# A change to a kernel

A Trainium2 kernel in raw Bass. Each change is traced through the code before it is run; then its result is given, and at the end why.

## The inputs

The reference program's inputs, by name, type and shape:

~~~text
x: float32 [10000, 128]
adj: float32 [10000, 10000]
L0_gnn_item_feat: float32 [10000, 128]
L0_gnn_W_item: float32 [128, 128]
L0_gnn_b_item: float32 [128]
L0_gnn_W_user: float32 [128, 128]
L0_gnn_b_user: float32 [128]
L1_gnn_W: float32 [128, 128]
L1_gnn_a: float32 [256, 1]
~~~

## The kernel

This version passes the check below. Parts that the changes do not touch are left out, as marked.

~~~python
from contextlib import ExitStack
import concourse.bass as bass
from concourse import mybir
ALU = mybir.AluOpType
ACT = mybir.ActivationFunctionType
F32 = mybir.dt.float32
U8 = mybir.dt.uint8
U32 = mybir.dt.uint32
AX_X = mybir.AxisListType.X
P = 128
D = 128
Q = 32
A = P // Q
IB = 512
TPB = IB // P
SB = 2 * IB
SPC = 8
LN_EPS = 1e-5
SLOPE = 0.2
F_CAP = 75.0
LEAST = 1e-37
LOWEST = -3.0e38
def resnorm_two_graph_layers(nc, x, adj, item, w_item, b_item, w_user, b_user, w_att, a_att, out):
    N = x.shape[0]
    NB = N // IB
    TAIL = N - NB * IB
    TG = -(-TAIL // Q)
    TW = TG * Q
    STEPS = -(-N // P)
    WIN = STEPS * Q
    BASE = [0, WIN, 2 * WIN, N - WIN]
    DUP = 3 * WIN - BASE[3]
    NC = -(-STEPS // SPC)
    LS = STEPS - (NC - 1) * SPC
    NP = NB * IB + IB
    HC = NC // 2
    RAW = 5
    HG = IB // Q // 2
    PW = 2 * SPC * Q
    UPB = NC
    HALVES = 2 * NC
    NK = (NB + 1) // 2
    KW = IB + TAIL
    TZ = D + 2
    OD = D + 1
    SG = 4
    SGROUPS = -(-STEPS // SG)
    S1 = 64
    WB = IB // 4
    assert NC % 2 == 0 and NB % 2 == 1 and UPB % RAW == 0 and 0 < DUP < P and TG > HG and NK == NC
    assert TAIL == 2 * P + 16 and S1 % SG == 0 and BASE[3] + S1 * Q <= NB * IB
    def steps_of(c):
        return SPC if c < NC - 1 else LS
    with ExitStack() as ctx:
        def sb(name, shape, dt=F32):
            return ctx.enter_context(nc.sbuf_tensor(name, shape, dt))
        def sem(name):
            return ctx.enter_context(nc.semaphore(name))
        mask_dram = nc.dram_tensor("mask_scratch", [NB + 1, P, NC * WB], U32, kind="Internal").ap()
        x1_dram = nc.dram_tensor("x1_scratch", [NP, D], F32, kind="Internal").ap()
        t_dram = nc.dram_tensor("t_scratch", [1, NP], F32, kind="Internal").ap()
        s_dram = nc.dram_tensor("s_scratch", [1, NP], F32, kind="Internal").ap()
# ... lines 63 to 66 left out
        sums, quot, relu_p, exp_n, x1_in = (area_h[:, 2 * uw + i * SB:2 * uw + (i + 1) * SB] for i in range(5))
# ... lines 68 to 82 left out
        item_in = area_p[:, 0:3 * SPC * D].rearrange("p (b s d) -> p b s d", b=3, d=D)
        item_t = area_p[:, 3 * SPC * D:5 * SPC * D].rearrange("p (b w) -> p b w", b=2)
        area_s = sb("area_s", [P, 4, IB])
        x_in = area_s[:, 0, :].rearrange("p (t d) -> p t d", d=D)
        x_t, yz = area_s[:, 1, :], area_s[:, 2, :]
        x1_rows = area_s[:, 3, :].rearrange("p (t d) -> p t d", d=D)
        o_out = area_s[:, 0:2, :].rearrange("p b (t d) -> p (b t) d", d=D)
        bit_of = sb("bit_of", [P, SPC], U32)
        bit_inv = sb("bit_inv", [P, STEPS])
        table_warm = sb("table_warm", [P, 1])
        z_right = sb("z_right", [P, TZ])
        ident = z_right[:, 0:P]
        ones = sb("ones", [P, P])
        drop_last = sb("drop_last", [P, P])
        w_in = sb("w_in", [P, 3, D])
        w_t = sb("w_t", [P, 3, D])
        a_cols = sb("a_cols", [P, 2])
        w_ts = sb("w_ts", [P, 2])
        w_fin = sb("w_fin", [P, OD])
        b_item_row = sb("b_item_row", [P, D])
        b_user_col = sb("b_user_col", [P, 1])
        eps_col = sb("eps_col", [P, 1])
        x1_acc = sb("x1_acc", [P, IB])
        x_mean = sb("x_mean", [P, P])
        wh_mean = sb("wh_mean", [P, D])
        ts_col = sb("ts_col", [P, 2, TPB])
        ts_row = sb("ts_row", [2 * TPB, P])
        t_max = sb("t_max", [P, NB + 2])
        t_part = sb("t_part", [P, 1])
        t_top = sb("t_top", [1, 1])
        shift = sb("shift", [P, 4])
        t_blocks = sb("t_blocks", [P, 3 * Q])
        t_cols = sb("t_cols", [P, 3 * Q])
        a_col = sb("a_col", [P, STEPS])
        ab_col = sb("ab_col", [P, STEPS])
        c_col = sb("c_col", [P, STEPS])
        den = sb("den", [P, 5, 2 * TPB])
        stats = sb("stats", [P, 2 * TPB, 6])
        mv = sb("mv", [P, 2 * TPB, 2])
        std_o = sb("std_o", [P, 2 * TPB])
        rstd_o = sb("rstd_o", [P, 2 * TPB])
        mean_r = sb("mean_r", [P, 2 * TPB])
        banks = [ctx.enter_context(nc.psum_tensor(f"bank{i}", [P, IB], F32)) for i in range(8)]
        acc1 = banks[0:2]
        ps_x, ps_z, ps_tst = banks[2], banks[3:5], banks[5]
        item_banks = (banks[4:6], banks[2:4])
        h_banks = (banks[0:2], banks[6:8])
        ps_setup = banks[6:8]
        acc2 = (banks[0:2], banks[2:4])
        ps_out = banks[4:7]
        ps_top = banks[7]
        weights_loaded = sem("weights_loaded")
        constants_made = sem("constants_made")
        weights_turned = sem("weights_turned")
        weights_turned_sb = sem("weights_turned_sb")
        wa_product = sem("wa_product")
        wa_sb = sem("wa_sb")
        setup_products = sem("setup_products")
        z_right_made = sem("z_right_made")
        item_loaded = [sem(f"item_loaded{i}") for i in range(3)]
        item_turned = sem("item_turned")
# ... lines 144 to 192 left out
        mask_loaded = [sem("mask_loaded0"), sem("mask_loaded1")]
        mask_unpacked = sem("mask_unpacked")
        weights_made = sem("weights_made")
        step_contracted = sem("step_contracted")
        sums_sb = sem("sums_sb")
        out_product = sem("out_product")
        den_sb = sem("den_sb")
        den_steps = sem("den_steps")
        quotients = sem("quotients")
        relu_halves = sem("relu_halves")
        exp_done = sem("exp_done")
        elu_done = sem("elu_done")
        x1_loaded = sem("x1_loaded")
        residual2_added = sem("residual2_added")
        norm2_stats = sem("norm2_stats")
        norm2_moments = sem("norm2_moments")
        norm2_deviations = sem("norm2_deviations")
        norm2_steps = sem("norm2_steps")
        rows_ready = sem("rows_ready")
        rows_stored = sem("rows_stored")
        block = ctx.enter_context(nc.Block())
        def blocks(eng, body):
            body(0, 0, IB, True)
            body(1, 1, IB, False)
            body(2, 0, IB, False)
            with eng.Fori(3, NB - 1, 2) as k:
                body(k, 1, IB, False)
                body(k + 1, 0, IB, False)
            body(NB, 1, TW, False)
        def super_blocks(eng, body):
            body(0, 0, SB, True)
            body(1, 1, SB, False)
            with eng.Fori(1, NK // 2 - 1) as half:
                body(2 * half, 0, SB, False)
                body(2 * half + 1, 1, SB, False)
            body(NK - 2, 0, SB, False)
            body(NK - 1, 1, KW, False)
        def is_first(k):
            return isinstance(k, int) and k == 0
        def tiles_of(width):
            return [(t, min(P, width - t * P)) for t in range(-(-width // P))]
        def load_adjacency(eng, k, u, width, quarters):
            pair, half, slot = u // 2, u % 2, u % RAW
            cols = PW if pair < HC - 1 else (SPC + LS) * Q
            if u >= RAW:
                v = u - RAW
                eng.wait_ge(half_turned, k * HALVES + 4 * (v // 2) + v % 2 + 3)
            elif not is_first(k):
                v = u + UPB - RAW
                eng.wait_ge(half_turned, (k - 1) * HALVES + 4 * (v // 2) + v % 2 + 3)
            for a in quarters:
                lo = BASE[a] + pair * PW
                if half == 0 or width == IB:
                    src = adj[bass.ds(k * IB + half * HG * Q, HG * Q), lo:lo + cols].rearrange("(g i) w -> i g w", i=Q)
                    dst = raw[a * Q:(a + 1) * Q, slot, :, 0:cols]
                else:
                    rows = TAIL - HG * Q
                    src = adj[N - rows:N, lo:lo + cols]
                    dst = raw[a * Q:a * Q + rows, slot, 0, 0:cols]
                eng.dma_start(dst, src).then_inc(adj_loaded[slot], 16)
        def load_item(eng, c, quarters):
            if c >= 3:
                eng.wait_ge(item_turned, c - 2)
            for a in quarters:
                rows = item[BASE[a] + c * SPC * Q:BASE[a] + (c * SPC + steps_of(c)) * Q, :]
                eng.dma_start(item_in[a * Q:(a + 1) * Q, c % 3, 0:steps_of(c), :],
                              rows.rearrange("(s j) d -> j s d", j=Q)).then_inc(item_loaded[c % 3], 16)
        @block.sync
        def _(sp):
# ... lines 262 to 268 left out
            def load_x(k, width):
                if not is_first(k):
                    sp.wait_ge(x_turned, k)
                if width == IB:
                    rows = x[bass.ds(k * IB, IB), :].rearrange("(t p) d -> p t d", p=P)
                    for t in (0, TPB // 2):
                        sp.dma_start(x_in[:, t:t + TPB // 2, :], rows[:, t:t + TPB // 2, :]).then_inc(x_loaded, 16)
                else:
                    full = TAIL // P
                    sp.dma_start(x_in[:, 0:full, :], x[NB * IB:NB * IB + full * P, :].rearrange("(t p) d -> p t d", p=P)).then_inc(x_loaded, 16)
                    sp.dma_start(x_in[0:TAIL - full * P, full, :], x[NB * IB + full * P:N, :]).then_inc(x_loaded, 16)
            for c in range(1, NC):
                load_item(sp, c, (0, 1))
# ... lines 282 to 288 left out
            def block_loads(k, par, width, first):
                for u in range(UPB):
                    if first and u < RAW:
                        continue
                    if u == 0:
                        load_x(k, width)
                    load_adjacency(sp, k, u, width, (0, 1))
            blocks(sp, block_loads)
            def load_mask(k, par):
                for half in range(2):
                    src = mask_dram[bass.ds(2 * k + half, 1), :, :].rearrange("o p (c w) -> (o p) c w", w=WB)
                    sp.dma_start(packed_in[:, par, :, half * WB:(half + 1) * WB], src).then_inc(mask_loaded[par], 16)
            def load_x1(k):
                if not is_first(k):
                    sp.wait_ge(residual2_added, k)
                sp.dma_start(x1_in.rearrange("p (t d) -> p t d", d=D),
                             x1_dram[bass.ds(k * SB, SB), :].rearrange("(t p) d -> p t d", p=P)).then_inc(x1_loaded, 16)
# ... lines 306 to 315 left out
            def load_right(part):
                lo, hi = ((0, S1 // 2), (S1 // 2, S1), (S1, STEPS))[part]
                for a in range(A):
                    rows = x1_dram[BASE[a] + lo * Q:BASE[a] + hi * Q, :]
                    sp.dma_start(awh[a * Q:(a + 1) * Q, lo:hi, :], rows.rearrange("(s j) d -> j s d", j=Q)).then_inc(awh_loaded[part], 16)
            last = NB * HALVES
            sp.wait_ge(h_ready, NC)
# ... lines 323 to 332 left out
            sp.wait_ge(half_turned, last + 2 * 8)
            sp.dma_start(f_row[:, 0:SB], s_dram[:, 0:SB].to_broadcast([P, SB])).then_inc(s_loaded[0], 16)
            load_right(1)
            sp.wait_ge(chunk_contracted, NC * (NB + 1))
# ... lines 337 to 342 left out
            sp.wait_ge(s_stored_dram, 16 * (NB + 1))
            sp.dma_start(f_row[:, SB:NP], s_dram[:, SB:NP].to_broadcast([P, NP - SB])).then_inc(s_loaded[1], 16)
            for half in range(2):
                sp.wait_ge(masks_stored[half], 16 * (NB + 1))
            def layer2(k, par, width, first):
                if not (isinstance(k, int) and k >= NK - 1):
                    if not (isinstance(k, int) and k >= NK - 2):
                        sp.wait_ge(mask_unpacked, (k + 1) * NC)
                        load_mask(k + 2, par)
                    load_x1(k + 1)
            super_blocks(sp, layer2)
        @block.gpsimd
        def _(pool):
            nc.gpsimd.memset(ones[:, :], 1.0).then_inc(constants_made, 1)
            nc.gpsimd.memset(ident, 0.0).then_inc(constants_made, 1)
            pool.wait_ge(constants_made, 2)
            nc.gpsimd.affine_select(out=ident, in_=ident, compare_op=ALU.not_equal, fill=1.0, base=0,
                                    pattern=[[-1, P]], channel_multiplier=1).then_inc(constants_made, 1)
            for n in range(SPC):
                bit = 1 << (SPC - 1 - n)
                nc.gpsimd.memset(bit_of.bitcast(U8)[:, 4 * n:4 * n + 4], bit)
                last = nc.gpsimd.memset(bit_inv[:, n:STEPS:SPC], 1.0 / bit)
            last.then_inc(constants_made, 1)
            nc.gpsimd.memset(eps_col[:, :], LN_EPS)
            nc.gpsimd.memset(x1_acc[:, :], 0.0)
            nc.gpsimd.memset(t_blocks[:, :], 0.0)
            nc.gpsimd.memset(t_max[:, :], LOWEST).then_inc(constants_made, 1)
            pool.wait_ge(constants_made, 4)
            nc.gpsimd.affine_select(out=drop_last[:, :], in_=ident, compare_op=ALU.not_equal, fill=-1.0, base=1 - P,
                                    pattern=[[0, P]], channel_multiplier=1).then_inc(constants_made, 1)
            pool.wait_ge(constants_made, 6)
            nc.gpsimd.affine_select(out=drop_last[:, :], in_=drop_last[:, :], compare_op=ALU.not_equal, fill=0.0, base=2 - 2 * P,
                                    pattern=[[1, P]], channel_multiplier=1).then_inc(constants_made, 1)
            whole = DUP // Q
            pool.wait_ge(constants_made, 7)
            nc.gpsimd.memset(bit_inv[3 * Q:P, 0:whole], 0.0).then_inc(constants_made, 1)
            pool.wait_ge(constants_made, 8)
            nc.gpsimd.memset(bit_inv[3 * Q:3 * Q + DUP % Q, whole:whole + 1], 0.0).then_inc(constants_made, 1)
            pool.wait_ge(constants_made, 9)
            pool.wait_ge(h_ready, 1)
            nc.gpsimd.memset(h[3 * Q:P, 0:whole, :], 0.0).then_inc(h_cleared, 1)
            pool.wait_ge(h_cleared, 1)
            nc.gpsimd.memset(h[3 * Q:3 * Q + DUP % Q, whole:whole + 1, :], 0.0).then_inc(h_cleared, 1)
        @block.tensor
        def _(pe):
            def item_transposes(c):
                pe.wait_ge(item_loaded[c % 3], 16 * A * (c // 3 + 1))
                if c == 1:
                    pe.wait_ge(wa_sb, 1)
                if c >= 2:
                    pe.wait_ge(item_turned_sb, c - 1)
                for s in range(steps_of(c)):
                    mm = nc.tensor.transpose(item_banks[c % 2][s // 4][:, (s % 4) * P:(s % 4 + 1) * P], item_in[:, c % 3, s, :], ident)
                mm.then_inc(item_turned, 1)
            def h_products(c):
                pe.wait_ge(item_turned_sb, c + 1)
                if c >= 2:
                    pe.wait_ge(h_ready, c - 1)
                for s in range(steps_of(c)):
                    mm = nc.tensor.matmul(h_banks[c % 2][s // 4][:, (s % 4) * D:(s % 4 + 1) * D],
                                          item_t[:, c % 2, s * P:(s + 1) * P], w_t[:, 0, :], start=True, stop=True)
                mm.then_inc(h_product, 1)
# ... lines 405 to 426 left out
            def scores_back(k):
                pe.wait_ge(scores_made, k + 1)
                if not is_first(k):
                    pe.wait_ge(scores_sb, k)
                nc.tensor.transpose(ps_tst[0:2 * TPB, 0:P], ts_col[:, :, :].rearrange("p o t -> p (o t)"), ident).then_inc(scores_turned, 1)
            def contract(k, par, width, first):
# ... lines 433 to 439 left out
                for c in range(NC):
# ... lines 441 to 448 left out
                    for s in range(steps_of(c)):
                        mm = nc.tensor.matmul(acc1[par][:, 0:live], h[:, c * SPC + s, :],
                                              adj_t[:, c % 2, s * width:s * width + live],
                                              start=(c == 0 and s == 0), stop=(c == NC - 1 and s == LS - 1))
                    mm.then_inc(chunk_contracted, 1)
                    if not first:
                        if c == 2:
# ... lines 456 to 460 left out
            pe.wait_ge(constants_made, 7)
            nc.tensor.matmul(ps_setup[1][:, 0:D], drop_last[:, :], w_in[:, 2, :], start=True, stop=True).then_inc(setup_products, 1)
            blocks(pe, contract)
            z_rows(NB, TAIL)
            pe.wait_ge(top_partial, 1)
            nc.tensor.transpose(ps_top[0:1, 0:P], t_part[:, :], ident).then_inc(top_turned, 1)
            pe.wait_ge(top_found, 1)
            nc.tensor.matmul(ps_top[:, P:P + 1], ones[0:1, :], t_top[0:1, 0:1], start=True, stop=True).then_inc(top_broadcast, 1)
            scores_back(NB)
            def out_products(k, width):
                pe.wait_ge(sums_sb, 2 * (k + 1))
                if not is_first(k):
                    pe.wait_ge(quotients, k)
                for t, m in tiles_of(width):
                    mm = nc.tensor.matmul(ps_out[t // 3][0:m, (t % 3) * OD:(t % 3 + 1) * OD], sums[:, t * P:t * P + m], w_fin[:, :],
                                          start=True, stop=True)
                mm.then_inc(out_product, 1)
            def layer2(k, par, width, first):
                if not (isinstance(k, int) and k < 2):
                    pe.wait_ge(sums_sb, 2 * (k - 1))
                for b in range(STEPS):
                    if first and b % SG == 0:
# ... lines 483 to 490 left out
                    if first and b == 40:
                        pe.wait_ge(x1_summed, NB + 1)
                        for t in range(TPB):
                            mm = nc.tensor.matmul(ps_top[:, 0:P], x1_acc[:, t * P:(t + 1) * P], ones[:, :],
                                                  start=t == 0, stop=t == TPB - 1)
                        mm.then_inc(x1_sum_product, 1)
                    if first and b == 48:
                        pe.wait_ge(x1_mean_made, 1)
                        nc.tensor.matmul(ps_top[:, 2 * P:2 * P + D], x_mean[:, :], w_in[:, 2, :], start=True, stop=True).then_inc(wh_mean_product, 1)
            super_blocks(pe, layer2)
            out_products(NK - 1, KW)
        @block.vector
        def _(dve):
            dve.wait_ge(weights_turned, 1)
            for n in range(3):
                last = nc.vector.tensor_copy(w_t[:, n, :], banks[n][:, 0:D])
            last.then_inc(weights_turned_sb, 1)
            dve.wait_ge(wa_product, 1)
            nc.vector.tensor_copy(w_ts[:, :], banks[3][:, 0:2]).then_inc(wa_sb, 1)
            def half_transposed(k, c, half, width):
                u = 2 * (c // 2) + half
# ... lines 512 to 521 left out
            def residual(k, width):
                dve.wait_ge(relu_done, k + 1)
                nc.vector.tensor_tensor(yz[:, 0:width], yz[:, 0:width], x_t[:, 0:width], ALU.add).then_inc(residual_added, 1)
            def z_of(t):
                return ps_z[t // 2], (t % 2) * TZ
# ... lines 527 to 538 left out
            def scores(k, width):
                nt = len(tiles_of(width))
                dve.wait_ge(norm1_deviations, k + 1)
                nc.vector.reciprocal(rstd_o[:, 0:nt], std_o[:, 0:nt]).then_inc(norm1_reciprocals, 1)
                dve.wait_ge(norm1_reciprocals, k + 1)
                if not is_first(k):
# ... lines 545 to 576 left out
            def pack1(k, c, width):
                dve.wait_ge(mask_made, k * NC + c + 1)
                w = width // 4
                m = mask_out[:, c % 2, 0:SPC * width].bitcast(U32).rearrange("p (s w) -> p s w", s=SPC)
                nc.vector.scalar_tensor_tensor(out=packs[:, 0:4, 0:w], in0=m[:, 0:4, :], scalar=4, in1=m[:, 4:8, :],
                                               op0=ALU.logical_shift_left, op1=ALU.bitwise_or).then_inc(packed_to_4, 1)
            def pack2(k, c, width):
                dve.wait_ge(packed_to_4, k * NC + c + 1)
                w = width // 4
                nc.vector.scalar_tensor_tensor(out=packs[:, 4:6, 0:w], in0=packs[:, 0:2, 0:w], scalar=2, in1=packs[:, 2:4, 0:w],
                                               op0=ALU.logical_shift_left, op1=ALU.bitwise_or).then_inc(packed_to_2, 1)
            def pack3(k, c, width):
                dve.wait_ge(packed_to_2, k * NC + c + 1)
                if c % HC == 0 and not is_first(k):
                    dve.wait_ge(masks_stored[c // HC], 16 * k)
                w = width // 4
                at = (c % HC) * WB
                nc.vector.scalar_tensor_tensor(out=packed[:, c // HC, at:at + w], in0=packs[:, 4, 0:w], scalar=1,
                                               in1=packs[:, 5, 0:w], op0=ALU.logical_shift_left, op1=ALU.bitwise_or).then_inc(packed_to_1, 1)
            EARLY = (6, 8)
# ... lines 597 to 654 left out
            nc.vector.tensor_scalar(shift[:, 0:1], top, -1.0, None, ALU.mult)
            nc.vector.tensor_scalar(shift[:, 1:2], top, 1.0 - SLOPE, None, ALU.mult).then_inc(shifts_made, 1)
            def capped(k):
                dve.wait_ge(s_loaded[0 if is_first(k) else 1], 16)
                mine = f_row[:, 0:SB] if is_first(k) else f_row[:, bass.ds(k * SB, SB)]
                nc.vector.tensor_scalar(mine, mine, shift[:, 2:3], None, ALU.min).then_inc(s_capped, 1)
            def ab_columns(part):
                lo, hi = (0, S1) if part == 0 else (S1, STEPS)
                dve.wait_ge(columns_made, part + 1)
                nc.vector.tensor_tensor(ab_col[:, lo:hi], a_col[:, lo:hi], bit_inv[:, lo:hi], ALU.mult).then_inc(ab_made, 1)
            dve.wait_ge(shifts_made, 1)
            capped(0)
# ... lines 667 to 671 left out
            def unpack(k, par, width, c):
                w = width // 4
                n = steps_of(c)
                if c == 0:
                    dve.wait_ge(mask_loaded[par], (k + 1) * 16 if par == 1 else (k + 2) * 16)
                if is_first(k) and c == 0:
                    dve.wait_ge(chunk_contracted, NC * (NB + 1))
                if not (is_first(k) and c < 2):
                    dve.wait_ge(weights_made, k * STEPS + ((c - 1) * SPC if c > 0 else -LS))
                nc.vector.tensor_tensor(unpacked[:, c % 2, 0:n, 0:w], packed_in[:, par, c, None, 0:w].to_broadcast([P, n, w]),
                                        bit_of[:, 0:n, None].to_broadcast([P, n, w]), ALU.bitwise_and).then_inc(mask_unpacked, 1)
            def quotient(k, width):
                nt = len(tiles_of(width))
                dve.wait_ge(den_sb, k + 1)
                nc.vector.tensor_scalar(den[:, 1, 0:nt], den[:, 0, 0:nt], 0.0, None, ALU.is_equal)
                nc.vector.tensor_scalar(den[:, 2, 0:nt], den[:, 0, 0:nt], LEAST, None, ALU.max).then_inc(den_steps, 1)
                dve.wait_ge(den_steps, 4 * k + 1)
                nc.vector.tensor_tensor(den[:, 2, 0:nt], den[:, 1, 0:nt], den[:, 2, 0:nt], ALU.max).then_inc(den_steps, 1)
                dve.wait_ge(den_steps, 4 * k + 2)
                nc.vector.reciprocal(den[:, 3, 0:nt], den[:, 2, 0:nt]).then_inc(den_steps, 1)
                dve.wait_ge(den_steps, 4 * k + 3)
                nc.vector.tensor_scalar(den[:, 4, 0:nt], den[:, 3, 0:nt], -1.0, None, ALU.mult).then_inc(den_steps, 1)
                if is_first(k):
                    dve.wait_ge(wh_mean_ready, 1)
                else:
                    dve.wait_ge(rows_ready, k)
                for t, m in tiles_of(width):
                    at = (t % 3) * OD
                    last = nc.vector.scalar_tensor_tensor(out=quot[0:m, t * D:(t + 1) * D], in0=wh_mean[0:m, :], scalar=den[0:m, 1, t:t + 1],
                                                          in1=ps_out[t // 3][0:m, at:at + D], op0=ALU.mult, op1=ALU.add)
                last.then_inc(quotients, 1)
            def row_stats2(k, width):
                w = len(tiles_of(width)) * D
                dve.wait_ge(exp_done, k + 1)
                nc.vector.scalar_tensor_tensor(out=relu_p[:, 0:w], in0=exp_n[:, 0:w], scalar=-1.0, in1=relu_p[:, 0:w],
                                               op0=ALU.add, op1=ALU.add).then_inc(elu_done, 1)
                dve.wait_ge(elu_done, k + 1)
                dve.wait_ge(x1_loaded, 16 * (k + 1))
                nc.vector.tensor_tensor(quot[:, 0:w], relu_p[:, 0:w], x1_in[:, 0:w], ALU.add).then_inc(residual2_added, 1)
                dve.wait_ge(residual2_added, k + 1)
                nc.vector.nop(nofuse=True)
                for t, m in tiles_of(width):
                    last = nc.vector.bn_stats(stats[0:m, t, :], quot[0:m, t * D:(t + 1) * D])
                last.then_inc(norm2_stats, 1)
                dve.wait_ge(norm2_stats, k + 1)
                nc.vector.nop(nofuse=True)
                for t, m in tiles_of(width):
                    last = nc.vector.bn_aggr(mv[0:m, t, :], stats[0:m, t, :])
                last.then_inc(norm2_moments, 1)
            def scales2(k, width):
                nt = len(tiles_of(width))
                dve.wait_ge(norm2_deviations, k + 1)
                nc.vector.reciprocal(rstd_o[:, 0:nt], std_o[:, 0:nt]).then_inc(norm2_steps, 1)
                dve.wait_ge(norm2_steps, 2 * k + 1)
                nc.vector.scalar_tensor_tensor(out=mean_r[:, 0:nt], in0=mv[:, 0:nt, 0:1].rearrange("p t o -> p (t o)"), scalar=-1.0,
                                               in1=rstd_o[:, 0:nt], op0=ALU.mult, op1=ALU.mult).then_inc(norm2_steps, 1)
            def layer2(k, par, width, first):
                if first:
# ... lines 730 to 732 left out
                for c in range(NC):
# ... lines 734 to 736 left out
                    for n in range(steps_of(c)):
# ... lines 738 to 740 left out
                        elif not first:
                            dve.wait_ge(step_contracted, k * STEPS + (n - LS + 1 if n < LS else n - LS - SPC + 1))
                        lhs = f_row[:, k * SB:k * SB + width] if isinstance(k, int) else f_row[:, bass.ds(k * SB, width)]
                        nc.vector.scalar_tensor_tensor(out=prob[:, n, 0:width], in0=lhs, scalar=c_col[:, b:b + 1],
                                                       in1=unpacked[:, c % 2, n, 0:width // 4].bitcast(U8),
                                                       op0=ALU.max, op1=ALU.mult).then_inc(weights_made, 1)
                        if n == 2:
                            if c < NC - 1:
# ... lines 749 to 757 left out
                        if c == 2:
                            quotient(k - 1, SB)
                        if c == 4:
                            row_stats2(k - 1, SB)
                        if c == 5:
                            scales2(k - 1, SB)
                    if c == 6 and not (isinstance(k, int) and k == NK - 1):
                        capped(k + 1)
            super_blocks(dve, layer2)
            quotient(NK - 1, KW)
            row_stats2(NK - 1, KW)
            scales2(NK - 1, KW)
        @block.scalar
        def _(act):
            for c in range(NC):
                if c < 3:
                    load_item(act, c, (2, 3))
            for c in range(NC):
                act.wait_ge(item_turned, c + 1)
                if c + 3 < NC:
                    load_item(act, c + 3, (2, 3))
                if c == 2:
# ... lines 780 to 791 left out
            def mask_chunk(k, c, width):
                act.wait_ge(half_turned, k * HALVES + 2 * c + 2)
                if not (is_first(k) and c < 2):
                    act.wait_ge(packed_to_4, k * NC + c - 1)
                w = steps_of(c) * width
                nc.scalar.activation(mask_out[:, c % 2, 0:w], adj_t[:, c % 2, 0:w], ACT.Sign).then_inc(mask_made, 1)
            def store_masks(k, half):
                act.wait_ge(packed_to_1, k * NC + (half + 1) * HC)
                act.dma_start(mask_dram[bass.ds(k, 1), :, half * HC * WB:(half + 1) * HC * WB].rearrange("o p w -> (o p) w"),
                              packed[:, half, :]).then_inc(masks_stored[half], 16)
            def loads_ahead(k, c, nxt):
                for u in (c + RAW - 1, c + RAW):
                    if u < UPB:
                        load_adjacency(act, k, u, IB if nxt else TW, (2, 3))
                    elif nxt:
                        load_adjacency(act, k + 1, u - UPB, nxt, (2, 3))
            def relu(k, par, width):
                act.wait_ge(chunk_contracted, NC * (k + 1))
                if not is_first(k):
                    act.wait_ge(z_rows_ready, k)
                nc.scalar.activation(yz[:, 0:width], acc1[par][:, 0:width], ACT.Relu, bias=b_user_col[:, 0:1]).then_inc(relu_done, 1)
            def x_copied(k, live):
                act.wait_ge(x_turned, k + 1)
                if not is_first(k):
                    act.wait_ge(residual_added, k)
                nc.scalar.copy(x_t[:, 0:live], ps_x[:, 0:live]).then_inc(x_turned_sb, 1)
            def deviations(k, width):
                nt = len(tiles_of(width))
                act.wait_ge(norm1_moments, k + 1)
                if not is_first(k):
                    act.wait_ge(norm1_reciprocals, k)
                nc.scalar.activation(std_o[:, 0:nt], mv[:, 0:nt, 1:2].rearrange("p t o -> p (t o)"), ACT.Sqrt,
                                     bias=eps_col[:, 0:1]).then_inc(norm1_deviations, 1)
            def x1_stored(k):
                act.wait_ge(x1_rows_ready, k + 1)
                act.dma_start(x1_dram[bass.ds(k * IB, IB), :].rearrange("(t p) d -> p t d", p=P), x1_rows).then_inc(x1_stored_dram, 16)
            def scores_out(k):
                act.wait_ge(scores_turned, k + 1)
                if not is_first(k):
                    act.wait_ge(t_stored_dram, 16 * k)
                    act.wait_ge(s_stored_dram, 16 * k)
                nc.scalar.copy(ts_row[:, :], ps_tst[0:2 * TPB, 0:P]).then_inc(scores_sb, 1)
                act.wait_ge(scores_sb, k + 1)
                act.dma_start(t_dram[:, bass.ds(k * IB, IB)].rearrange("o (t p) -> (o t) p", p=P), ts_row[0:TPB, :]).then_inc(t_stored_dram, 16)
                act.dma_start(s_dram[:, bass.ds(k * IB, IB)].rearrange("o (t p) -> (o t) p", p=P), ts_row[TPB:2 * TPB, :]).then_inc(s_stored_dram, 16)
            def layer1(k, par, width, first, nxt=IB):
                live = width if width == IB else TAIL
                if first:
                    x_copied(k, live)
                for c in range(NC):
                    if c % 2 == 1:
                        loads_ahead(k, c, nxt)
                    mask_chunk(k, c, width)
                    if not first:
                        if c == 0:
                            relu(k - 1, 1 - par, IB)
                        if c == 1:
                            store_masks(k - 1, 1)
                        if c == 3:
                            x_copied(k, live)
                        if c == 4:
                            deviations(k - 1, IB)
                        if c == 6:
                            x1_stored(k - 1)
                        if c == 8:
                            scores_out(k - 1)
                    if c == HC + 1:
                        store_masks(k, 0)
            layer1(0, 0, IB, True)
            layer1(1, 1, IB, False)
            layer1(2, 0, IB, False)
            with act.Fori(3, NB - 3, 2) as k:
                layer1(k, 1, IB, False)
                layer1(k + 1, 0, IB, False)
            layer1(NB - 2, 1, IB, False)
            layer1(NB - 1, 0, IB, False, TW)
            layer1(NB, 1, TW, False, 0)
            relu(NB, 1, TAIL)
            deviations(NB, TAIL)
            nc.scalar.activation(table_warm[:, :], eps_col[:, :], ACT.Exp)
            def columns(part):
                lo, hi = (0, S1) if part == 0 else (S1, STEPS)
                act.wait_ge(t_cols_made, part + 1)
                t = t_cols[:, lo:hi]
                nc.scalar.activation(a_col[:, lo:hi], t, ACT.Exp, bias=shift[:, 0:1])
                nc.scalar.activation(c_col[:, lo:hi], t, ACT.Exp, bias=shift[:, 1:2], scale=-(1.0 - SLOPE)).then_inc(columns_made, 1)
            def f_part(k):
                act.wait_ge(s_capped, k + 1)
                mine = f_row[:, 0:SB] if is_first(k) else f_row[:, bass.ds(k * SB, SB)]
                nc.scalar.activation(mine, mine, ACT.Exp, bias=shift[:, 1:2], scale=1.0 - SLOPE).then_inc(f_ready, 1)
            def right_factors(lo, hi):
                for g in range(lo // SG, -(-hi // SG)):
                    n = min(hi, (g + 1) * SG)
                    for b in range(g * SG, n):
                        nc.scalar.activation(awh[:, b, 0:D - 1], awh[:, b, 0:D - 1], ACT.Copy, scale=ab_col[:, b:b + 1])
                    nc.scalar.copy(awh[:, g * SG:n, D - 1:D], ab_col[:, g * SG:n, None]).then_inc(right_ready, 1)
            act.wait_ge(shifts_made, 1)
            columns(0)
# ... lines 890 to 900 left out
            act.wait_ge(x1_sum_product, 1)
            nc.scalar.activation(x_mean[:, :], ps_top[:, 0:P], ACT.Copy, scale=1.0 / N).then_inc(x1_mean_made, 1)
            act.wait_ge(wh_mean_product, 1)
            nc.scalar.copy(wh_mean[:, :], ps_top[:, 2 * P:2 * P + D]).then_inc(wh_mean_ready, 1)
            act.wait_ge(ab_made, 2)
            act.wait_ge(awh_loaded[2], 16 * A)
            right_factors(S1, STEPS)
            f_part(1)
            def layer2(k, par, width, first):
                nt = len(tiles_of(width))
                w = nt * D
                act.wait_ge(step_contracted, STEPS * (k + 1))
                if not first:
                    act.wait_ge(out_product, k)
                nc.scalar.copy(sums[:, 0:IB], acc2[par][0][:, 0:IB]).then_inc(sums_sb, 1)
                nc.scalar.copy(sums[:, IB:width], acc2[par][1][:, 0:width - IB]).then_inc(sums_sb, 1)
                act.wait_ge(out_product, k + 1)
                if not first:
                    act.wait_ge(den_steps, 4 * k)
                for q in range(-(-nt // 3)):
                    m = min(3, nt - 3 * q)
                    last = nc.scalar.copy(den[:, 0, 3 * q:3 * q + m, None],
                                          ps_out[q][:, 0:m * OD].rearrange("p (t d) -> p t d", d=OD)[:, :, D:OD])
                last.then_inc(den_sb, 1)
                act.wait_ge(quotients, k + 1)
                act.wait_ge(den_steps, 4 * k + 4)
                if not first:
                    act.wait_ge(residual2_added, k)
                for t, m in tiles_of(width):
                    mine = slice(t * D, (t + 1) * D)
                    last = nc.scalar.activation(exp_n[0:m, mine], quot[0:m, mine], ACT.Relu, scale=den[0:m, 4, t:t + 1])
                last.then_inc(relu_halves, 1)
                for t, m in tiles_of(width):
                    mine = slice(t * D, (t + 1) * D)
                    nc.scalar.activation(relu_p[0:m, mine], quot[0:m, mine], ACT.Relu, scale=den[0:m, 3, t:t + 1])
                act.wait_ge(relu_halves, k + 1)
                nc.scalar.activation(exp_n[:, 0:w], exp_n[:, 0:w], ACT.Exp, scale=-1.0).then_inc(exp_done, 1)
                act.wait_ge(norm2_moments, k + 1)
                if not first:
                    act.wait_ge(norm2_steps, 2 * k)
                nc.scalar.activation(std_o[:, 0:nt], mv[:, 0:nt, 1:2].rearrange("p t o -> p (t o)"), ACT.Sqrt,
                                     bias=eps_col[:, 0:1]).then_inc(norm2_deviations, 1)
                act.wait_ge(norm2_steps, 2 * k + 2)
                if not first:
                    act.wait_ge(rows_stored, 32 * k)
                for t, m in tiles_of(width):
                    last = nc.scalar.activation(o_out[0:m, t, :], quot[0:m, t * D:(t + 1) * D], ACT.Identity, bias=mean_r[0:m, t:t + 1],
                                                scale=rstd_o[0:m, t:t + 1])
                last.then_inc(rows_ready, 1)
                act.wait_ge(rows_ready, k + 1)
                if width == SB:
                    rows = out[bass.ds(k * SB, SB), :].rearrange("(t p) d -> p t d", p=P)
                    for t in (0, TPB):
                        act.dma_start(rows[:, t:t + TPB, :], o_out[:, t:t + TPB, :]).then_inc(rows_stored, 16)
                else:
                    lo, full = (NK - 1) * SB, (N - (NK - 1) * SB) // P
                    act.dma_start(out[lo:lo + full * P, :].rearrange("(t p) d -> p t d", p=P), o_out[:, 0:full, :]).then_inc(rows_stored, 16)
                    act.dma_start(out[lo + full * P:N, :], o_out[0:N - lo - full * P, full, :]).then_inc(rows_stored, 16)
                if not (isinstance(k, int) and k >= NK - 2):
                    f_part(k + 2)
            super_blocks(act, layer2)
            act.wait_ge(rows_stored, 32 * NK)
_INS = ['x', 'adj', 'L0_gnn_item_feat', 'L0_gnn_W_item', 'L0_gnn_b_item', 'L0_gnn_W_user', 'L0_gnn_b_user', 'L1_gnn_W', 'L1_gnn_a']
def kernel(**inputs):
    import numpy as _np
    import concourse.bacc as _bacc
    from concourse import mybir as _mybir
    from concourse.bass_utils import run_bass_kernel_spmd as _run
    nc = _bacc.Bacc("TRN2", target_bir_lowering=False, num_devices=1)
    arrays, args = {}, []
    for name in _INS:
        a = _np.ascontiguousarray(inputs[name])
        arrays[f"in_{name}_dram"] = a
        args.append(nc.dram_tensor(f"in_{name}_dram", a.shape, _mybir.dt.from_np(a.dtype), kind="ExternalInput").ap())
    out = nc.dram_tensor("out_0_dram", inputs['x'].shape, _mybir.dt.float32, kind="ExternalOutput").ap()
    resnorm_two_graph_layers(nc, *args, out)
    r = _run(nc, [arrays], core_ids=[0])
    return r.results[0]["out_0_dram"]
~~~

## The check

Each version is built for the chip and then run in the instruction-level simulator with its race detector on. The run must end, and the outputs must be finite and agree with the reference within bounds. A version can fail by a data race, a semaphore race, a deadlock, NaN or inf, wrong values, a read of memory that it has not written, or a refusal by the build. The simulator fills memory that was never written with NaN and refuses most reads of bytes that still belong to an earlier tile.

## Change 1, to the kernel above

~~~diff
--- before.py
+++ after.py
@@ -89,7 +89,7 @@
         o_out = area_s[:, 0:2, :].rearrange("p b (t d) -> p (b t) d", d=D)
         bit_of = sb("bit_of", [P, SPC], U32)
         bit_inv = sb("bit_inv", [P, STEPS])
-        table_warm = sb("table_warm", [P, 1])
+        table_warm = sb("table_warm", [P, 3])
         z_right = sb("z_right", [P, TZ])
         ident = z_right[:, 0:P]
         ones = sb("ones", [P, P])
@@ -116,7 +116,7 @@
         a_col = sb("a_col", [P, STEPS])
         ab_col = sb("ab_col", [P, STEPS])
         c_col = sb("c_col", [P, STEPS])
-        den = sb("den", [P, 5, 2 * TPB])
+        den = sb("den", [P, 4, 2 * TPB])
         stats = sb("stats", [P, 2 * TPB, 6])
         mv = sb("mv", [P, 2 * TPB, 2])
         std_o = sb("std_o", [P, 2 * TPB])
@@ -131,6 +131,7 @@
         acc2 = (banks[0:2], banks[2:4])
         ps_out = banks[4:7]
         ps_top = banks[7]
+        ps_last = banks[4:8]
         weights_loaded = sem("weights_loaded")
         constants_made = sem("constants_made")
         weights_turned = sem("weights_turned")
@@ -199,7 +200,6 @@
         den_sb = sem("den_sb")
         den_steps = sem("den_steps")
         quotients = sem("quotients")
-        relu_halves = sem("relu_halves")
         exp_done = sem("exp_done")
         elu_done = sem("elu_done")
         x1_loaded = sem("x1_loaded")
@@ -210,6 +210,15 @@
         norm2_steps = sem("norm2_steps")
         rows_ready = sem("rows_ready")
         rows_stored = sem("rows_stored")
+        pair_product = sem("pair_product")
+        pair_den = sem("pair_den")
+        pair_quotient = sem("pair_quotient")
+        pair_exp = sem("pair_exp")
+        pair_elu = sem("pair_elu")
+        pair_residual = sem("pair_residual")
+        pair_stats = sem("pair_stats")
+        pair_rows = sem("pair_rows")
+        pair_rows_dve = sem("pair_rows_dve")
         block = ctx.enter_context(nc.Block())
         def blocks(eng, body):
             body(0, 0, IB, True)
@@ -231,6 +240,9 @@
             return isinstance(k, int) and k == 0
         def tiles_of(width):
             return [(t, min(P, width - t * P)) for t in range(-(-width // P))]
+        def last_pairs():
+            tiles = tiles_of(KW)
+            return [(g, tiles[2 * g:2 * g + 2]) for g in range(-(-len(tiles) // 2))]
         def load_adjacency(eng, k, u, width, quarters):
             pair, half, slot = u // 2, u % 2, u % RAW
             cols = PW if pair < HC - 1 else (SPC + LS) * Q
@@ -351,6 +363,9 @@
                         load_mask(k + 2, par)
                     load_x1(k + 1)
             super_blocks(sp, layer2)
+            sp.wait_ge(pair_rows_dve, 1)
+            lo = (NK - 1) * SB
+            sp.dma_start(out[lo:lo + 4 * P, :].rearrange("(t p) d -> p t d", p=P), o_out[:, 0:4, :]).then_inc(rows_stored, 16)
         @block.gpsimd
         def _(pool):
             nc.gpsimd.memset(ones[:, :], 1.0).then_inc(constants_made, 1)
@@ -498,7 +513,13 @@
                         pe.wait_ge(x1_mean_made, 1)
                         nc.tensor.matmul(ps_top[:, 2 * P:2 * P + D], x_mean[:, :], w_in[:, 2, :], start=True, stop=True).then_inc(wh_mean_product, 1)
             super_blocks(pe, layer2)
-            out_products(NK - 1, KW)
+            pe.wait_ge(quotients, NK - 1)
+            for g, tiles in last_pairs():
+                pe.wait_ge(sums_sb, 2 * NK - 1 if g < 2 else 2 * NK)
+                for t, m in tiles:
+                    mm = nc.tensor.matmul(ps_last[g][0:m, (t % 2) * OD:(t % 2 + 1) * OD], sums[:, t * P:t * P + m], w_fin[:, :],
+                                          start=True, stop=True)
+                mm.then_inc(pair_product, 1)
         @block.vector
         def _(dve):
             dve.wait_ge(weights_turned, 1)
@@ -685,12 +706,10 @@
                 dve.wait_ge(den_sb, k + 1)
                 nc.vector.tensor_scalar(den[:, 1, 0:nt], den[:, 0, 0:nt], 0.0, None, ALU.is_equal)
                 nc.vector.tensor_scalar(den[:, 2, 0:nt], den[:, 0, 0:nt], LEAST, None, ALU.max).then_inc(den_steps, 1)
-                dve.wait_ge(den_steps, 4 * k + 1)
+                dve.wait_ge(den_steps, 3 * k + 1)
                 nc.vector.tensor_tensor(den[:, 2, 0:nt], den[:, 1, 0:nt], den[:, 2, 0:nt], ALU.max).then_inc(den_steps, 1)
-                dve.wait_ge(den_steps, 4 * k + 2)
+                dve.wait_ge(den_steps, 3 * k + 2)
                 nc.vector.reciprocal(den[:, 3, 0:nt], den[:, 2, 0:nt]).then_inc(den_steps, 1)
-                dve.wait_ge(den_steps, 4 * k + 3)
-                nc.vector.tensor_scalar(den[:, 4, 0:nt], den[:, 3, 0:nt], -1.0, None, ALU.mult).then_inc(den_steps, 1)
                 if is_first(k):
                     dve.wait_ge(wh_mean_ready, 1)
                 else:
@@ -703,11 +722,12 @@
             def row_stats2(k, width):
                 w = len(tiles_of(width)) * D
                 dve.wait_ge(exp_done, k + 1)
-                nc.vector.scalar_tensor_tensor(out=relu_p[:, 0:w], in0=exp_n[:, 0:w], scalar=-1.0, in1=relu_p[:, 0:w],
-                                               op0=ALU.add, op1=ALU.add).then_inc(elu_done, 1)
+                nc.vector.scalar_tensor_tensor(out=relu_p[:, 0:w], in0=exp_n[:, 0:w], scalar=1.0, in1=relu_p[:, 0:w],
+                                               op0=ALU.min, op1=ALU.add).then_inc(elu_done, 1)
                 dve.wait_ge(elu_done, k + 1)
                 dve.wait_ge(x1_loaded, 16 * (k + 1))
-                nc.vector.tensor_tensor(quot[:, 0:w], relu_p[:, 0:w], x1_in[:, 0:w], ALU.add).then_inc(residual2_added, 1)
+                nc.vector.scalar_tensor_tensor(out=quot[:, 0:w], in0=relu_p[:, 0:w], scalar=-1.0, in1=x1_in[:, 0:w],
+                                               op0=ALU.add, op1=ALU.add).then_inc(residual2_added, 1)
                 dve.wait_ge(residual2_added, k + 1)
                 nc.vector.nop(nofuse=True)
                 for t, m in tiles_of(width):
@@ -764,9 +784,53 @@
                     if c == 6 and not (isinstance(k, int) and k == NK - 1):
                         capped(k + 1)
             super_blocks(dve, layer2)
-            quotient(NK - 1, KW)
-            row_stats2(NK - 1, KW)
+            def last_quotient(g, tiles):
+                dve.wait_ge(pair_product, g + 1)
+                lo, n = 2 * g, len(tiles)
+                d_in = ps_last[g][:, 0:n * OD].rearrange("p (t d) -> p t d", d=OD)[:, :, D:OD]
+                nc.vector.tensor_scalar(den[:, 1, lo:lo + n, None], d_in, 0.0, None, ALU.is_equal)
+                nc.vector.tensor_scalar(den[:, 2, lo:lo + n, None], d_in, LEAST, None, ALU.max).then_inc(pair_den, 1)
+                dve.wait_ge(pair_den, 3 * g + 1)
+                nc.vector.tensor_tensor(den[:, 2, lo:lo + n], den[:, 1, lo:lo + n], den[:, 2, lo:lo + n], ALU.max).then_inc(pair_den, 1)
+                dve.wait_ge(pair_den, 3 * g + 2)
+                nc.vector.reciprocal(den[:, 3, lo:lo + n], den[:, 2, lo:lo + n]).then_inc(pair_den, 1)
+                for t, m in tiles:
+                    at = (t % 2) * OD
+                    last = nc.vector.scalar_tensor_tensor(out=quot[0:m, t * D:(t + 1) * D], in0=wh_mean[0:m, :], scalar=den[0:m, 1, t:t + 1],
+                                                          in1=ps_last[g][0:m, at:at + D], op0=ALU.mult, op1=ALU.add)
+                last.then_inc(pair_quotient, 1)
+            def last_stats(g, tiles):
+                mine = slice(2 * g * D, (2 * g + len(tiles)) * D)
+                dve.wait_ge(pair_exp, g + 1)
+                nc.vector.scalar_tensor_tensor(out=relu_p[:, mine], in0=exp_n[:, mine], scalar=1.0, in1=relu_p[:, mine],
+                                               op0=ALU.min, op1=ALU.add).then_inc(pair_elu, 1)
+                dve.wait_ge(pair_elu, g + 1)
+                nc.vector.scalar_tensor_tensor(out=quot[:, mine], in0=relu_p[:, mine], scalar=-1.0, in1=x1_in[:, mine],
+                                               op0=ALU.add, op1=ALU.add).then_inc(pair_residual, 1)
+                dve.wait_ge(pair_residual, g + 1)
+                nc.vector.nop(nofuse=True)
+                for t, m in tiles:
+                    last = nc.vector.bn_stats(stats[0:m, t, :], quot[0:m, t * D:(t + 1) * D])
+                last.then_inc(pair_stats, 1)
+            dve.wait_ge(rows_ready, NK - 1)
+            for g, tiles in last_pairs():
+                last_quotient(g, tiles)
+            dve.wait_ge(x1_loaded, 16 * NK)
+            for g, tiles in last_pairs():
+                last_stats(g, tiles)
+            dve.wait_ge(pair_stats, len(last_pairs()))
+            nc.vector.nop(nofuse=True)
+            for t, m in tiles_of(KW):
+                last = nc.vector.bn_aggr(mv[0:m, t, :], stats[0:m, t, :])
+            last.then_inc(norm2_moments, 1)
             scales2(NK - 1, KW)
+            dve.wait_ge(norm2_steps, 2 * NK)
+            dve.wait_ge(rows_stored, 32 * (NK - 1))
+            nc.vector.nop(nofuse=True)
+            for t, m in tiles_of(KW)[0:4]:
+                last = nc.vector.tensor_scalar(o_out[0:m, t, :], quot[0:m, t * D:(t + 1) * D], rstd_o[0:m, t:t + 1], mean_r[0:m, t:t + 1],
+                                               ALU.mult, ALU.add)
+            last.then_inc(pair_rows_dve, 1)
         @block.scalar
         def _(act):
             for c in range(NC):
@@ -868,7 +932,7 @@
             layer1(NB, 1, TW, False, 0)
             relu(NB, 1, TAIL)
             deviations(NB, TAIL)
-            nc.scalar.activation(table_warm[:, :], eps_col[:, :], ACT.Exp)
+            nc.scalar.activation(table_warm[:, 0:1], eps_col[:, :], ACT.Exp)
             def columns(part):
                 lo, hi = (0, S1) if part == 0 else (S1, STEPS)
                 act.wait_ge(t_cols_made, part + 1)
@@ -914,27 +978,27 @@
                     act.wait_ge(out_product, k)
                 nc.scalar.copy(sums[:, 0:IB], acc2[par][0][:, 0:IB]).then_inc(sums_sb, 1)
                 nc.scalar.copy(sums[:, IB:width], acc2[par][1][:, 0:width - IB]).then_inc(sums_sb, 1)
+                if isinstance(k, int) and k == NK - 1:
+                    return
                 act.wait_ge(out_product, k + 1)
                 if not first:
-                    act.wait_ge(den_steps, 4 * k)
+                    act.wait_ge(den_steps, 3 * k)
                 for q in range(-(-nt // 3)):
                     m = min(3, nt - 3 * q)
                     last = nc.scalar.copy(den[:, 0, 3 * q:3 * q + m, None],
                                           ps_out[q][:, 0:m * OD].rearrange("p (t d) -> p t d", d=OD)[:, :, D:OD])
                 last.then_inc(den_sb, 1)
                 act.wait_ge(quotients, k + 1)
-                act.wait_ge(den_steps, 4 * k + 4)
+                act.wait_ge(den_steps, 3 * k + 3)
                 if not first:
                     act.wait_ge(residual2_added, k)
                 for t, m in tiles_of(width):
                     mine = slice(t * D, (t + 1) * D)
-                    last = nc.scalar.activation(exp_n[0:m, mine], quot[0:m, mine], ACT.Relu, scale=den[0:m, 4, t:t + 1])
-                last.then_inc(relu_halves, 1)
+                    nc.scalar.activation(relu_p[0:m, mine], quot[0:m, mine], ACT.Relu, scale=den[0:m, 3, t:t + 1])
                 for t, m in tiles_of(width):
                     mine = slice(t * D, (t + 1) * D)
-                    nc.scalar.activation(relu_p[0:m, mine], quot[0:m, mine], ACT.Relu, scale=den[0:m, 3, t:t + 1])
-                act.wait_ge(relu_halves, k + 1)
-                nc.scalar.activation(exp_n[:, 0:w], exp_n[:, 0:w], ACT.Exp, scale=-1.0).then_inc(exp_done, 1)
+                    last = nc.scalar.activation(exp_n[0:m, mine], quot[0:m, mine], ACT.Exp, scale=den[0:m, 3, t:t + 1])
+                last.then_inc(exp_done, 1)
                 act.wait_ge(norm2_moments, k + 1)
                 if not first:
                     act.wait_ge(norm2_steps, 2 * k)
@@ -948,18 +1012,37 @@
                                                 scale=rstd_o[0:m, t:t + 1])
                 last.then_inc(rows_ready, 1)
                 act.wait_ge(rows_ready, k + 1)
-                if width == SB:
-                    rows = out[bass.ds(k * SB, SB), :].rearrange("(t p) d -> p t d", p=P)
-                    for t in (0, TPB):
-                        act.dma_start(rows[:, t:t + TPB, :], o_out[:, t:t + TPB, :]).then_inc(rows_stored, 16)
-                else:
-                    lo, full = (NK - 1) * SB, (N - (NK - 1) * SB) // P
-                    act.dma_start(out[lo:lo + full * P, :].rearrange("(t p) d -> p t d", p=P), o_out[:, 0:full, :]).then_inc(rows_stored, 16)
-                    act.dma_start(out[lo + full * P:N, :], o_out[0:N - lo - full * P, full, :]).then_inc(rows_stored, 16)
+                rows = out[bass.ds(k * SB, SB), :].rearrange("(t p) d -> p t d", p=P)
+                for t in (0, TPB):
+                    act.dma_start(rows[:, t:t + TPB, :], o_out[:, t:t + TPB, :]).then_inc(rows_stored, 16)
                 if not (isinstance(k, int) and k >= NK - 2):
                     f_part(k + 2)
             super_blocks(act, layer2)
-            act.wait_ge(rows_stored, 32 * NK)
+            nc.scalar.activation(table_warm[:, 1:2], eps_col[:, :], ACT.Exp)
+            for g, tiles in last_pairs():
+                act.wait_ge(pair_quotient, g + 1)
+                for t, m in tiles:
+                    mine = slice(t * D, (t + 1) * D)
+                    nc.scalar.activation(relu_p[0:m, mine], quot[0:m, mine], ACT.Relu, scale=den[0:m, 3, t:t + 1])
+                    last = nc.scalar.activation(exp_n[0:m, mine], quot[0:m, mine], ACT.Exp, scale=den[0:m, 3, t:t + 1])
+                last.then_inc(pair_exp, 1)
+            nc.scalar.activation(table_warm[:, 2:3], eps_col[:, :], ACT.Sqrt)
+            nt = len(tiles_of(KW))
+            act.wait_ge(norm2_moments, NK)
+            act.wait_ge(norm2_steps, 2 * (NK - 1))
+            nc.scalar.activation(std_o[:, 0:nt], mv[:, 0:nt, 1:2].rearrange("p t o -> p (t o)"), ACT.Sqrt,
+                                 bias=eps_col[:, 0:1]).then_inc(norm2_deviations, 1)
+            act.wait_ge(rows_stored, 32 * (NK - 1))
+            act.wait_ge(norm2_steps, 2 * NK)
+            for t, m in tiles_of(KW)[4:]:
+                last = nc.scalar.activation(o_out[0:m, t, :], quot[0:m, t * D:(t + 1) * D], ACT.Identity, bias=mean_r[0:m, t:t + 1],
+                                            scale=rstd_o[0:m, t:t + 1])
+            last.then_inc(pair_rows, 1)
+            lo, full = (NK - 1) * SB, (N - (NK - 1) * SB) // P
+            act.wait_ge(pair_rows, 1)
+            act.dma_start(out[lo + 4 * P:lo + full * P, :].rearrange("(t p) d -> p t d", p=P), o_out[:, 4:full, :]).then_inc(rows_stored, 16)
+            act.dma_start(out[lo + full * P:N, :], o_out[0:N - lo - full * P, full, :]).then_inc(rows_stored, 16)
+            act.wait_ge(rows_stored, 32 * NK + 16)
 _INS = ['x', 'adj', 'L0_gnn_item_feat', 'L0_gnn_W_item', 'L0_gnn_b_item', 'L0_gnn_W_user', 'L0_gnn_b_user', 'L1_gnn_W', 'L1_gnn_a']
 def kernel(**inputs):
     import numpy as _np
~~~

### Trace

1. The diff, in order:
 - `table_warm` becomes [P, 3]; `den` becomes [P, 4, 8]; `ps_last = banks[4:8]` is a new view.
 - `relu_halves` goes; nine `pair_*` semaphores arrive, plus the helper `last_pairs`.
 - sync: a final store of `o_out[:, 0:4, :]` on `rows_stored`.
 - tensor: `out_products(NK - 1, KW)` is replaced by pair products.
 - vector: `quotient` has three `den_steps`, not four; `row_stats2` uses min with 1.0 and then -1.0; the last block has `last_quotient`, `last_stats`, `bn_aggr`, `scales2` and a four-tile normalisation.
 - scalar: early return at NK - 1, Exp read directly from `quot`, new tail code, final wait at `32 * NK + 16`.

2. Constants. The asserts need NC even, NC a multiple of 5 and NK == NC. NC = 10 gives NK = 10, NB = 19, TAIL = 272, N = 10000, STEPS = 79, LS = 7, consistently. KW = 784, so there are seven tiles, the last with m = 16. `last_pairs` gives (0,1), (2,3), (4,5), (6): four groups for four banks, 258 columns at most out of 512.

3. Does any index use the removed row of `den`? Printed uses are rows 0 to 3, in range. `relu_halves` had one increment and one wait, both removed. SBUF shrinks by 24 bytes net. Semaphores grow by eight; about 80 declaration lines precede them, under the 256 on the core, of which some are reserved.

4. `den_steps` per block: max gives 3k+1, the combined max 3k+2, reciprocal 3k+3. For k = 0: 1, 2, 3; k = 5: 16, 17, 18; k = 8: 25, 26, 27. Scalar waits `3 * k` before rewriting `den[:, 0]` and `3 * k + 3` before using `den[:, 3]`. These match, and no wait remains at a multiple of 4.

5. ELU algebra. Before: relu(x) + exp(-relu(-x)) - 1. Now: relu(x) + min(exp(x), 1), then -1 with the residual. For x > 0 this is x + 1 - 1; for x < 0, exp(x) - 1. Could exp overflow? x is a weighted mean of projected, normalised rows, or `wh_mean` where the denominator is zero (den 2 becomes 1), so it stays moderate. Only 0:m rows reach Exp, so no stale row is exponentiated.

6. Ordering inside the steady loop. `exp_n` and `relu_p` are rewritten after `residual2_added >= k`, whose vector instruction is the last of their readers. `exp_done` rides on the last Exp; the Trainium skill calls ScalarE's queue strict FIFO, so the preceding Relus are covered as well. The in-place Exp that needed `relu_halves` no longer exists.

7. Early return at k = 9. Scalar waits for `step_contracted` 790 and `out_product` 9, writes both halves of `sums`, and takes `sums_sb` to 19 and 20. `out_product` reaches 9 from blocks 0 to 8, the call for block 8 standing in left-out lines of tensor's `layer2`. Nothing printed asks for `out_product` 10, `den_sb` 10, `rows_ready` 10 or `residual2_added` 10: vector asks `rows_ready` NK - 1 = 9, and sync's last `load_x1(9)` asks `residual2_added` 9.

8. Tensor tail. It waits `quotients >= 9`, which is `quotient(8)`, after scalar's copies out of banks 4 to 6. Groups 0 and 1 wait for 19 and read columns 0:512 of `sums`; groups 2 and 3 wait for 20 and read 512:784. Is bank 7 free? Its printed late reader is scalar's `wh_mean` copy, before scalar's block 0 sums and hence before `sums_sb` 19. While vector reads bank 4 + g, tensor only moves on to later banks; scalar reads banks 2 and 3. No bank is shared at one time.

9. Group 3 writes only partitions 0:16 of bank 7, yet `d_in` reads all 128 partitions at column 128. Who wrote the rest? `ps_top[:, P:P + 1]` is exactly column 128, written on all partitions by the `top_broadcast` matmul with `t_top`, a finite value. Later `start=True` matmuls in bank 7 clear written-bits, not data, as the Trainium skill states for PSUM. The passing `quotient` likewise reads three slices of a bank after later starts cleared their bits. The derived rows 16 and up in `den` are read by nobody, since users take 0:m.

10. `last_quotient` by hand: g = 0 gives `pair_den` 1, 2, 3; g = 3 gives 10, 11, 12, and the waits are 3g+1 and 3g+2. Reciprocal's result is read by scalar under `pair_quotient` alone. The later vector instructions carry that increment, VectorE is strict FIFO, and its next op does not start until the pipe empties, so the reciprocal has finished. Vector's own scalar operand `den[:, 1]` was waited for. The tensor_scalar operands are [P, n, 1] on both sides, one PSUM input each; the STT mixes SBUF `wh_mean` and PSUM. Legal.

11. Reuse of `quot` and `den[:, 3]`: `rows_ready >= 9` comes after scalar's last reads for block 8. Scalar's writes to `relu_p` and `exp_n` follow `pair_quotient`, later on vector than `row_stats2(8)`.

12. `last_stats`: `pair_exp` g+1, then `pair_elu`, `pair_residual`, each waited before its dependent. For tile 6, partitions 16 and up of `relu_p` and `exp_n` hold block 8's full-width values: written and finite. `x1_loaded` 160 is ten loads; the tenth spans rows 9216 to 10240 = NP. All groups' quotients are issued before any `pair_exp` wait, so scalar and vector do not wait in a circle.

13. Moments: `pair_stats` 4, `norm2_moments` 10, scalar waits 10 and `norm2_steps` 18, `norm2_deviations` 10, `scales2(9)` gives 19 and 20. Every wait has its source. The table-warming writes use separate columns and `eps_col`.

14. Output. Vector writes tiles 0 to 3, scalar tiles 4 to 6; disjoint. Vector computes quot * rstd + mean_r after waiting for 20. Sync stores rows 9216 to 9728; scalar stores 9728 to 9984 and 9984 to 10000. Complete, no overlap.

15. Can `rows_stored >= 288` be met by the wrong increments? Blocks 0 to 8 give 9 * 32 = 288. Sync's store follows `pair_rows_dve`, whose producer already waited for 288, so its 16 can never stand in for an older store. Scalar's wait at 288 may run beside sync's increments, but any value there already includes all eighteen old stores. Final total: 288 + 16 + 32 = 336 = `32 * NK + 16`, every increment needed.

16. Weighing. No missing producer, cycle or unordered reuse was found. The riskiest new access is the full-height read of bank 7's column 128, closed by `ps_top[:, P:P + 1]`; next is the shared `rows_stored`, closed by vector's wait on `32 * (NK - 1)` before `pair_rows_dve`. The forecast is that the version will pass, with left-out lines of tensor's `layer2` as the remaining uncertainty.

Verdict before the run: it passes the check (chance of passing: 88 in 100).

### Result

The version passed the check. It also gave the right result on a Trainium2 chip.

## Why change 1 passed

A near version failed with a data race:

~~~text
RaceCondition: Single-core race (core 0)
WRITE(area_s) without proper synchronization with prior op READ(area_s) that updates rows_stored to 288, but this WRITE only waited on rows_stored >= 256. The prior op is SDMA packets on HWDGE queue of Activation (qActDynamicHW) engines 0,1,2,3,4,5,6,7,8,9,10,11,12,13,14,15 (#537 on engine 0).
Prior Instruction I-7804 : ACT DMACopy out=[dt.float32@out_0_dram_set+1114112:[[128, 128], [16384, 4], [1, 128]]] in=[dt.float32@area_s_set+512:[[2048, 128], [128, 4], [1, 128]]] queue=qActDynamicHW mode=Copy oob_is_err=True cce_op=AluOpType.bypass single_packet=False ant_dge_precooked=True  update:S[rows_stored]+=16
[cut]
~~~

From that version to this one:

~~~diff
--- before.py
+++ after.py
@@ -1033,4 +1033,5 @@
             nc.scalar.activation(std_o[:, 0:nt], mv[:, 0:nt, 1:2].rearrange("p t o -> p (t o)"), ACT.Sqrt,
                                  bias=eps_col[:, 0:1]).then_inc(norm2_deviations, 1)
+            act.wait_ge(rows_stored, 32 * (NK - 1))
             act.wait_ge(norm2_steps, 2 * NK)
             for t, m in tiles_of(KW)[4:]:
~~~

`o_out` is reused. In the kernel before the change, scalar's `act.wait_ge(rows_stored, 32 * k)` guarded the last block too. The new `return` at `NK - 1` skips it, so the tail must bring its own.

Block 8 issues two stores, which take `rows_stored` from 256 to 288. The second reads tiles 4 to 7, and scalar's tail rewrites tiles 4 to 6. The line `act.wait_ge(rows_stored, 32 * (NK - 1))`, with NK = 10, holds that write until 288.

The near version lacked only this line. Its message gives a DMA read of `area_s_set+512`, which is 4 * 128, going to out offset 1114112, which is row 8704 = 8 * 1024 + 512. A write to `area_s` had waited only for 256, the value of scalar's wait in block 8. The message does not print the writer; likely it is scalar's first `o_out` activation of the tail.

Scalar's `norm2_steps` wait does not help, because vector finishes `scales2(NK - 1, KW)` before its own wait for 288. Vector's wait covers only tiles 0 to 3.

The rule comes from the message and from the DMA page: a transfer is known to have finished with its buffer once its full increment has arrived, and issuing it on scalar's queue does not order scalar's later activations behind it. The near version on a chip: not run.

The trace in hindsight. The forecast was right. Step 15 came nearest: it counts 9 * 32 = 288 and notes scalar's wait there. It treats that wait only as a question of which increments meet it, not as the guard on scalar's rewrite of tiles 4 to 6. Step 14 checks that the new writers are disjoint and that the stored rows are complete, but not which older store still reads the tiles, and step 16 credits vector's wait alone.
Step 10 is false in "its next op does not start until the pipe empties": the VectorE page says a next op that is not held starts earlier, and that the DRAIN is no visibility fence. The order rests on the increment of the later instruction in the FIFO.
Step 9 is false in "are read by nobody": the max and the reciprocal in `last_quotient` read all 128 partitions of `den`. This does no harm, because the values there are written, and the users of the results in `den[:, 1]` and `den[:, 3]` take 0:m.
Step 7 rests on left-out lines for `out_product` 9, and step 5 guesses the range of x. The pass settles both for the tested inputs.

To carry over. When the last trip of a loop is peeled off behind an early return and its work is split between engines, list each wait the return skips and check that every engine that now rewrites a buffer still being stored waits for the full count, itself or through an instruction that another engine issues after its own wait for it.
